# A change to a kernel

A Trainium2 kernel in raw Bass. Each change is traced through the code before it is run; then its result is given, and at the end why.

## The inputs

The reference program's inputs, by name, type and shape:

~~~text
x: float32 [2, 1024, 256]
ctx_1024: float32 [2, 77, 256]
fside_1x16xSxS2_0: float32 [1, 16, 1024, 77]
mask_Bx1x1xS2_ff0: float32 [2, 1, 1, 77]
L0_attn_Wq: float32 [256, 256]
L0_attn_Wk: float32 [256, 256]
L0_attn_Wv: float32 [256, 256]
L0_attn_Wff: float32 [256, 256]
L0_attn_bff: float32 [256]
L0_xattn_Wq: float32 [256, 1024]
L0_xattn_Wk: float32 [256, 1024]
L0_xattn_Wv: float32 [256, 1024]
L0_xattn_Wo: float32 [1024, 256]
L0_xattn_bo: float32 [256]
L0_ffn_ln_g: float32 [256]
L0_ffn_ln_b: float32 [256]
L0_ffn_attn_w: float32 [256, 256]
L0_ffn_attn_b: float32 [256]
L0_ffn_gate_w: float32 [256, 8]
L0_ffn_w1: float32 [8, 256, 1024]
L0_ffn_b1: float32 [8, 1024]
L0_ffn_w2: float32 [8, 1024, 256]
L0_ffn_b2: float32 [8, 256]
L0_ffn_next_w: float32 [256, 256]
L0_ffn_next_b: float32 [256]
L1_attn_adj_rows: int32 [32768]
L1_attn_adj_cols: int32 [32768]
L1_attn_adj_vals: float32 [32768]
L1_attn_wq: float32 [256, 64]
L1_attn_wk: float32 [256, 64]
L1_attn_wv_w: float32 [256, 256]
L1_attn_wv_b: float32 [256]
L1_attn_qkv_w: float32 [256, 1536]
L1_attn_out_w: float32 [512, 256]
L1_attn_out_b: float32 [256]
L1_attn_conv_w: float32 [8, 1, 33, 1]
L1_xattn_Wq: float32 [256, 1024]
L1_xattn_Wk: float32 [256, 1024]
L1_xattn_Wv: float32 [256, 1024]
L1_xattn_Wo: float32 [1024, 256]
L1_ffn_Wg: float32 [8, 256, 256]
L1_ffn_Wu: float32 [8, 256, 256]
L1_ffn_Wd: float32 [8, 256, 256]
L1_ffn_Wr: float32 [256, 8]
L1_ffn_temperature: float32 [1]
~~~

## The kernel

This version passes the check below. Parts that the changes do not touch are left out, as marked.

~~~python
from contextlib import ExitStack
import numpy as np
import concourse.bass as bass
from concourse import mybir
F32 = mybir.dt.float32
F32R = mybir.dt.float32r
BF16 = mybir.dt.bfloat16
I32 = mybir.dt.int32
ALU = mybir.AluOpType
ACT = mybir.ActivationFunctionType
AX = mybir.AxisListType.X
class Signal:
# ... lines 13 to 26 left out
    def wait_ge(self, signal, n):
        self.wait_value(signal, signal.base + n * signal.step)
# ... lines 29 to 76 left out
    def over(self, name, first, skip, shape, dt=F32R):
        return self.nc.alloc_sbuf_tensor_at(name, shape, dt, offset=self.places[first] + skip)
def mm(pe, o, l, r, first=True, last=True):
# ... lines 80 to 99 left out
class Edges:
# ... lines 101 to 114 left out
        self.PL = sb(c, "e_PL", [128, 4])
# ... lines 116 to 192 left out
    def edges_sp(self, sp):
        A = self.K.A
# ... lines 195 to 234 left out
    def lot_dve(self, v, i):
        lot = slice(64 * i, 64 * i + 64)
# ... lines 237 to 278 left out
def stats_dve(K, v, var_dve, sd_act, before):
    SA = K.SA
# ... lines 281 to 294 left out
def stage_a(K, block):
# ... lines 296 to 334 left out
    ou_act, sel_pe, rb_dve, rq_dve, out_pe, out_dve, var_dve, sd_act, norm_done, xn_pe, xn_act = K.signals(11)
    E = K.edges
    ROOTS = (slice(0, 8), slice(8, 12), slice(12, 16))
    U = [(b, g4, qh) for b in range(2) for g4 in range(4) for qh in range(2)]
    def schedule():
# ... lines 340 to 374 left out
        for i in range(8):
            at(8, (9 + 2 * i if i < 4 else 9 + 3 * i), "out", 0, i)
            at(10, 2 * i + 2, "norm", i)
            at(10, 2 * i + 4, "turn", i)
        at(10, 0, "root", 0)
# ... lines 380 to 388 left out
        for u in range(16):
            for n in range(16):
# ... lines 391 to 406 left out
                if u:
                    if n == 3:
                        yield "spread", u - 1
                    if n == 7:
                        yield "recip", u - 1
                    if n == 11:
                        yield "scale", u - 1
# ... lines 414 to 425 left out
        yield "scale", 15
        for i in range(4):
            yield "out", 1, i
        yield "root", 1
        for i in range(4, 8):
            yield "out", 1, i
            yield "norm", 4 + i
            yield "turn", 4 + i
        yield "root", 2
        for i in range(12, 16):
            yield "norm", i
            yield "turn", i
# ... lines 438 to 440 left out
    for job in jobs:
        if job[0] in ("s", "out") or job[:3] == ("prep", 0, 0) or job == ("scale", 15):
            place[job] = 2 * (couples % 2)
            couples += 1
        elif job[0] in ("st", "xt", "prep", "prep_v", "turn", "ctx", "m") or job[0] == "sums":
# ... lines 446 to 456 left out
    def tensor(_):
        free = {}
# ... lines 459 to 461 left out
        for job in jobs:
# ... lines 463 to 471 left out
            elif kind == "prep":
                b, gi, half, which = a
                W = WP[which]
                src = slice(b * 1024 + half * 512, b * 1024 + half * 512 + 512)
# ... lines 476 to 481 left out
            elif kind == "prep_v":
                b, kt = a
                src = slice(b * 1024 + kt * 128, b * 1024 + kt * 128 + 128)
# ... lines 485 to 506 left out
            elif kind == "s":
# ... lines 508 to 514 left out
                for e in range(2):
                    rows = slice(64 * e, 64 * e + 48)
# ... lines 517 to 526 left out
            elif kind == "st":
# ... lines 528 to 533 left out
                rows = slice(64 * e, 64 * e + 64)
# ... lines 535 to 550 left out
            elif job == ("scale", 15):
# ... lines 552 to 555 left out
                free[bk] = (rb_dve, 2)
# ... lines 557 to 569 left out
            elif kind == "turn":
# ... lines 571 to 575 left out
    def vector(_):
# ... lines 577 to 586 left out
        for job in jobs:
            kind, *a = job
            bk = place.get(job)
            if kind == "prep":
                b, gi, half, which = a
                H, L = HL[2 * which], HL[2 * which + 1]
                cols = slice(half * 512, half * 512 + 512)
# ... lines 594 to 617 left out
            elif kind == "recip":
# ... lines 619 to 623 left out
            elif kind == "scale" and a[0] == 15:
# ... lines 625 to 627 left out
                for h in range(2):
                    cols = slice(256 * h, 256 * h + 256)
                    ins = v.e.reciprocal(RB[1][:, cols], bank(bk)[:, cols])
                    v.step(ins, rb_dve)
# ... lines 632 to 644 left out
            elif kind == "root":
                r, = a
                v.wait_ge(sd_act, r + 1)
                v.step(v.e.reciprocal(K.SA[:, ROOTS[r], 8], K.SA[:, ROOTS[r], 9]))
            elif kind == "norm":
                t, = a
                standard(K, v, t, X[:, t, :]).then_inc(*norm_done.up())
    def stack(q, k, part):
# ... lines 653 to 657 left out
        S, parts = ((QS, (0, 1, 0)), (KS, (2, 2, 3)))[part % 2]
        e, r = divmod(part // 2, 3)
        rows = slice(64 * (k % 2) + 32 * e, 64 * (k % 2) + 32 * e + 32)
        dma(q, S[i][64 * e + 16 * r:64 * e + 16 * r + 16, :, :], HL[parts[r]][rows, :]).then_inc(*stack_in[i].up())
    def scalar(_):
        s.wait_ge(eps_pool, 1)
        for job in jobs:
            kind, *a = job
            bk = place.get(job)
            if kind in ("xt", "turn"):
                i, = a
                s.wait_ge(xt_pe if kind == "xt" else xn_pe, i + 1)
                if kind == "turn":
# ... lines 671 to 674 left out
            elif kind == "prep":
                b, gi, half, which = a
                cols = slice(half * 512, half * 512 + 512)
# ... lines 678 to 703 left out
            elif kind == "st":
# ... lines 705 to 711 left out
                s.e.activation(PB[t % NP][:, e, :], bank(bk), ACT.Exp, scale=1.0 / 16).then_inc(*st_act.up())
# ... lines 713 to 725 left out
            elif kind == "root":
                r, = a
                s.wait_ge(var_dve, r + 1)
                s.e.activation(K.SA[:, ROOTS[r], 9], K.SA[:, ROOTS[r], 7], ACT.Sqrt,
                               bias=K.epsc[:, 0:1]).then_inc(*sd_act.up())
    def gpsimd(_):
# ... lines 732 to 745 left out
        for job in jobs:
# ... lines 747 to 761 left out
            elif kind == "scale" and a[0] < 15:
# ... lines 763 to 769 left out
    def sync(_):
# ... lines 771 to 773 left out
        def load(n, W, landed):
            dma(sp, W, A[n].rearrange("(c p) n -> p c n", p=128)).then_inc(*landed.up())
        load_x(0)
        load_x(1)
        load("L0_attn_WqT", WL[0], wq_in)
        load("L0_attn_WkT", WL[1], wk_in)
        load("L0_attn_WvT", WV[:, :, :], wv_in)
# ... lines 781 to 784 left out
        for job in jobs:
# ... lines 786 to 791 left out
            elif kind == "weights":
                for k in (6, 7):
                    sp.wait_ge(stack_in[k % 3], 12 * (k // 3 + 1))
                K.W0.load(sp, A, "k", "L0_xattn_Wk")
                K.W0.load(sp, A, "q", "L0_xattn_Wq")
# ... lines 797 to 828 left out
            elif kind == "recip":
# ... lines 830 to 841 left out
class Weights:
# ... lines 843 to 845 left out
    def load(self, sp, A, which, name):
        if which in "qk":
            W, landed = (self.WQ, self.wq_in) if which == "q" else (self.WK, self.wk_in)
            for k in range(2):
                dma(sp, W[k], A[name][128 * k:128 * k + 128, :]).then_inc(*landed.up())
        else:
            W, landed = (self.WV, self.wv_in) if which == "v" else (self.WO, self.wo_in)
            dma(sp, W, A[name].rearrange("(c p) n -> p c n", p=128)).then_inc(*landed.up())
def stage_ctx(K, block, pre, scale, W, first):
# ... lines 855 to 888 left out
    groups = [slice(0, 6), slice(6, 12), slice(12, 16)]
# ... lines 890 to 892 left out
    def schedule():
# ... lines 894 to 905 left out
        for i in range(16 + lag):
# ... lines 907 to 915 left out
            if first:
                if 6 <= i < 9:
                    yield "xt", 2 * i - 12
                if 1 <= i < 17:
                    yield "turn", i - 1
# ... lines 921 to 925 left out
            else:
# ... lines 927 to 932 left out
                if 1 <= i < 17:
                    yield "turn", i - 1
                if 4 < i < 20 and i % 4 == 1:
                    yield "root", (i - 5) // 4
                if 5 < i < 20 and i % 4 == 2:
                    yield "norm", (i - 6) // 4
# ... lines 939 to 955 left out
    def tensor(_):
        K.behind(pe)
        free = {}
# ... lines 959 to 961 left out
        for job in jobs:
# ... lines 963 to 1026 left out
            elif kind == "turn":
# ... lines 1028 to 1069 left out
    def vector(_):
        K.behind(v)
        for job in jobs:
# ... lines 1073 to 1144 left out
            elif kind == "xt" and first:
                i, = a
                cols = slice(128 * i, 128 * i + 128)
# ... lines 1148 to 1151 left out
            elif kind == "norm":
                q, = a
                four = slice(4 * (q % 2), 4 * (q % 2) + 4)
# ... lines 1155 to 1159 left out
    def scalar(_):
        K.behind(s)
        for job in jobs:
# ... lines 1163 to 1184 left out
            elif kind == "exp":
                i, = a
                ss = SS[i % 2]
                if first:
                    s.wait_ge(sub_dve, 3 * (i + 1))
                    s.e.activation(ss[:, :, :], ss[:, :, :], ACT.Exp, scale=scale).then_inc(*exp_act.up())
# ... lines 1191 to 1196 left out
            elif kind == "turn":
# ... lines 1198 to 1212 left out
            elif kind == "root":
                q, = a
                four = slice(4 * (q % 2), 4 * (q % 2) + 4)
# ... lines 1216 to 1231 left out
    def sync(_):
# ... lines 1233 to 1237 left out
        if first:
            dma(sp, K.ZB[:, :], A["L0_xattn_bo"].rearrange("(o d) -> o d", o=1).broadcast_to([128, 256])).then_inc(*bo_in.up())
            W.load(sp, A, "v", "L0_xattn_Wv")
            W.load(sp, A, "o", "L0_xattn_Wo")
# ... lines 1242 to 1263 left out
        else:
            K.experts.load_router(sp, A)
            for e in range(2):
                K.experts.load(sp, A, e)
    K.run(block, tensor, vector, scalar, gpsimd, sync)
    c.close()
def stage_c(K, block):
    A, X, XT, ident, bank = K.A, K.X, K.XT, K.ident, K.bank
    pe, v, s, g, sp = K.pe, K.dve, K.act, K.pool, K.sp
    E = K.edges
    c = ExitStack()
    sb = K.sb
    NP = 5
    QH = [sb(c, f"c_QH{i}", [128, 512], F32R) for i in range(3)]
    QL = [sb(c, f"c_QL{i}", [128, 512], F32R) for i in range(3)]
    KH = [sb(c, f"c_KH{i}", [128, 1024], F32R) for i in range(2)]
    KL = [sb(c, f"c_KL{i}", [128, 1024], F32R) for i in range(2)]
    MR = [sb(c, f"c_MR{i}", [128, 512], F32R) for i in range(3)]
    ON = sb(c, "c_ON", [128, 128], F32R)
    VV = sb(c, "c_VV", [128, 8, 1024])
    OT = K.OT
    PB = [sb(c, f"c_P{i}", [128, 2, 512]) for i in range(NP)]
    AC = [sb(c, f"c_AC{i}", [128, 2, 512]) for i in range(2)]
    SR = sb(c, "c_SR", [128, 512])
    SQ = sb(c, "c_SQ", [128, 8])
    RQ = sb(c, "c_RQ", [128, 8])
    RB = [sb(c, f"c_RB{i}", [128, 512]) for i in range(2)]
    W0 = K.W0
    MX = sb(c, "c_MX", [128, 2, 2, 4, 2])
    MM = sb(c, "c_MM", [128, 8])
    MT = sb(c, "c_MT", [8, 2, 128], F32R)
    split_w = K.over("c_WS", "LS", 0, [128, 2, 2, 2, 128])
    WS = [[split_w[:, w, part, :, :] for part in range(2)] for w in range(2)]
    XH = [K.coarse[:, k, :] for k in range(2)]
    WOF, WVF = K.fine[0][:, :, :], K.over("c_WVF", "b_WV", 0, [128, 2, 1024])[:, :, :]
    mdram = K.nc.dram_tensor("c_m", [2, 8, 128], F32R, kind="Internal").ap()
    sdram = K.nc.dram_tensor("c_s", [2, 512], F32, kind="Internal").ap()
    rdram = K.nc.dram_tensor("c_r", [128, 8], F32, kind="Internal").ap()
    m_out = [K.landing() for _ in range(2)]
    m_in = [K.landing() for _ in range(2)]
    s_out, s_in, r_out, r_in = [K.landing() for _ in range(4)]
    fill_pool, ws_act, ws_dve = K.signals(3)
    fine_in, wo_in = [K.landing() for _ in range(2)]
    k_pe, kh_act, kl_dve, q_pe, qh_act, ql_dve = K.signals(6)
    smax_pe, smax_dve, mrow_dve, mrow_pe, mt_dve = K.signals(5)
    st_pe, st_act, pv_pe, acc_dve, acc_pool, sum_pe, sr_act, rq_dve, rb_dve, ou_act, ot_pool = K.signals(11)
    xv_pe, xv_act, v_pe, v_act, v_dve = K.signals(5)
# ... lines 1311 to 1319 stand in the diff
        for w in (1, 0):
            yield "coarse", 0, w
            yield "fine", 0, w
        yield "prep_k", 0, 0
        yield "prep_q", 0
        yield "prep_k", 0, 1
        yield "prep_q", 1
        for b in range(2):
            yield "turn_x", b, 0
            for kt in range(8):
                if kt < 7:
                    yield "turn_x", b, kt + 1
                yield "prep_v", b, kt
                if kt < 6:
                    yield "send", 2
                if b == 0:
                    yield "s", 0, kt
                    if kt >= 4:
                        yield "s", 1, kt - 4
            for w in (1, 0):
                yield "coarse", 8 * b + 1, w
                yield "fine", 8 * b + 1, w
            if b:
                yield "fetch", 2
            if b == 0:
                yield "row", 0
                yield "m", 0
            else:
                for t in range(8):
                    yield "out", t
                    if t % 2:
                        yield "send", 1
                yield "root", 0
            for w in range(16 * b, 16 * b + 16):
                first = w == 16 * b
                for n in range(8):
                    yield "st", w, n
                    if n == 5 and w + 1 < W:
                        yield "m", w + 1
                    if w in (16, 17) and n in (2, 3):
                        for t in range(2):
                            yield "norm", 4 * (w - 16) + 2 * (n - 2) + t
                    if w % 2 and w % 16 != 15 and w // 2 + 2 < 16:
                        if n in (2, 3):
                            yield "coarse", w // 2 + 2, 3 - n
                        if n == 4:
                            yield "fine", w // 2 + 2, 1
                            yield "fine", w // 2 + 2, 0
                    if 3 <= n < lead(w) + 3:
                        yield "add", w, n - 3
                    if n - 1 > lead(w):
                        yield "acc", w, n - 1
                    if n == 0 and not first:
                        yield "acc", w - 1, 7
                    if w in (17, 18) and n % 2 == 0:
                        yield "turn", 4 * (w - 17) + n // 2
                    if n == 1 and not first and w - 2 >= 16 * b:
# ... lines 1377 to 1382 stand in the diff
                        continue
                    ahead = w + 1 if n < 4 else w + 2
                    if ahead < W:
                        yield "s", ahead, (n + 3) % 8
                    if n in (1, 7) and w % 2 == 0 and w + 2 < W:
                        yield "prep_k", w // 2 + 1, n // 7
                    if n == 3 - w % 2 * 2 and w + 2 < W:
                        yield "prep_q", w + 2
                    if n > 1:
                        yield "pv", w, n - 3
                    elif not first:
                        yield "pv", w - 1, 6
                        yield "turn_ou", w - 1
                    if n == 5 and not first:
                        yield "sum", w - 1
                    if ahead < W:
# ... lines 1399 to 1405 stand in the diff
            w = 16 * b + 15
            yield "add", w, 5
# ... lines 1408 to 1432 stand in the diff
    def tensor(_):
        K.behind(pe)
        free = {}
        def bank_free(bk):
            if bk in free:
                pe.wait_ge(*free[bk])
        def product(w, P, bk, src):
            b = P // 8
            pe.wait_ge(ws_dve, 2 * P + 2 - w)
            if b:
                pe.wait_ge(fine_in, 2 if P > 8 else 1)
            fine = WVF if P > 8 else WOF
            high, low = WS[w]
            parts = [(W, part, k) for k in range(2) for W, part in (
                (high, XH[k][:, src]), (low, XH[k][:, src]), (high, fine[:, k, src.start - 1024 * b:src.stop - 1024 * b]))]
            for q, (W, part, k) in enumerate(parts):
                ins = mm(pe, bank(bk), W[:, k, :], part, q == 0, q == 5)
            return ins
        for job in jobs:
            kind, *a = job
            if kind == "prep_k":
                P, half = a
                b, p = divmod(P, 8)
                bk = prep_bank(P, True)
                src = slice(b * 1024 + half * 512, b * 1024 + half * 512 + 512)
                bank_free(bk)
                product(1, P, bk, src).then_inc(*k_pe.up())
                free[bk] = (kl_dve, nth[job])
            elif kind == "prep_q":
                w, = a
                b, u = divmod(w, 16)
                p, qh = divmod(u, 2)
                bk = prep_bank(w // 2, False)
                src = slice(b * 1024 + qh * 512, b * 1024 + qh * 512 + 512)
                bank_free(bk)
                product(0, w // 2, bk, src).then_inc(*q_pe.up())
                free[bk] = (ql_dve, w + 1)
            elif kind == "s":
                w, j = a
                P = w // 2
                kh, qt = divmod(j, 4)
                pe.wait_ge(qh_act, w + 1)
                pe.wait_ge(kh_act, 2 * P + kh + 1)
                bank_free(0)
                for h in range(2):
                    rows = slice(64 * h, 64 * h + 64)
                    ins = mm(pe, bank(h), QH[w % 3][rows, qt * 128:qt * 128 + 128],
                             KH[P % 2][rows, 512 * kh:512 * kh + 512])
                ins.then_inc(*smax_pe.up())
                free[0] = (smax_dve, nth[job])
            elif kind == "m":
                w, = a
                pe.wait_ge(mrow_dve, w + 1)
                bank_free(7)
                pe.e.transpose(bank(7)[0:8, 0:128], MM[:, :], ident[:, :]).then_inc(*mrow_pe.up())
                free[7] = (mt_dve, w + 1)
            elif kind == "st":
                w, kt = a
                P, t = w // 2, 8 * w + kt
                bk = 2 + 2 * (t % 2)
                cols = slice(kt * 128, kt * 128 + 128)
                pe.wait_ge(ql_dve, w + 1)
                pe.wait_ge(kl_dve, 2 * P + kt // 4 + 1)
                bank_free(bk)
                bank_free(bk + 1)
                for i, (left, right) in enumerate(((KH[P % 2][:, cols], QH[w % 3]), (KH[P % 2][:, cols], QL[w % 3]),
                                                   (KL[P % 2][:, cols], QH[w % 3]), (ON[:, :], MR[w % 3]))):
                    if i == 3:
                        pe.wait_ge(m_in[w % 2], 2 * (w // 2 + 1))
                    for h in range(2):
                        rows = slice(64 * h, 64 * h + 64)
                        ins = mm(pe, bank(bk + h), left[rows, :], right[rows, :], i == 0, i == 3)
                ins.then_inc(*st_pe.up())
                free[bk] = free[bk + 1] = (st_act, t + 1)
            elif kind == "pv":
                w, kt = a
                b, u = divmod(w, 16)
                p, t = u // 2, 8 * w + kt
                pe.wait_ge(st_act, t + 2)
                pe.wait_ge(v_act, 8 * (b + 1))
                pe.wait_ge(v_dve, 8 * (b + 1))
                if kt == 0:
                    bank_free(6)
                for i in range(2):
                    for h in range(2):
                        ins = mm(pe, bank(6)[64 * h:64 * h + 64, :], VV[:, kt + i, 128 * p + 64 * h:128 * p + 64 * h + 64],
                                 PB[(t + i) % NP][:, h, :], kt + i == 0, kt + i == 7)
                ins.then_inc(*pv_pe.up())
                free[6] = (ou_act, w + 1)
            elif kind == "sum":
                w, = a
                pe.wait_ge(acc_dve, leads(w + 1))
                if not direct(w):
                    pe.wait_ge(acc_pool, 7 * (w + 1) - leads(w + 1))
                bank_free(7)
# ... lines 1528 to 1534 stand in the diff
                bank_free(bk)
                transposed(K, pe, X, 8 * b + kt, bk, xv_pe)
                free[bk] = (xv_act, nth[job])
            elif kind == "prep_v":
                b, kt = a
                xk = halves(K.LS[:, kt % 4, :])
                pe.wait_ge(xv_act, nth[job])
                for h in range(2):
                    bk = 2 + 2 * (kt % 2) + h
                    bank_free(bk)
                    mm(pe, bank(bk), xk[:, 0, :], W0.WV[:, 0, 512 * h:512 * h + 512], True, False)
                    mm(pe, bank(bk), xk[:, 1, :], W0.WV[:, 1, 512 * h:512 * h + 512], False, True).then_inc(*v_pe.up())
                    free[bk] = (v_dve if h else v_act, nth[job])
            elif kind == "out":
                t, = a
                bk = 2 + t % 4
                pe.wait_ge(ot_pool, 16 * (t // 8) + 15 + t % 8 // 4)
                pe.wait_ge(wo_in, 1)
                bank_free(bk)
                for p in range(8):
                    ins = mm(pe, bank(bk)[:, 0:256], OT[:, p, t % 8 * 128:t % 8 * 128 + 128], W0.WO[:, p, :], p == 0, p == 7)
                ins.then_inc(*wo_pe.up())
                free[bk] = (wo_dve, t + 1)
            elif kind == "turn":
                t, = a
                bk = turn_bank(t)
                bank_free(bk)
                pe.wait_ge(norm_done, t + 1)
                transposed(K, pe, X, t, bk, xt_pe)
                free[bk] = (xt_act, t + 1)
    def prep_bank(P, key):
        return 7 if P or key else 6
    def weight(w, P, k):
        return (W0.WQ, W0.WK)[w][k][:, P % 8 * 128:P % 8 * 128 + 128]
    def vector(_):
        K.behind(v)
        for job in jobs:
            kind, *a = job
            if kind == "fine":
                P, w = a
                v.wait_ge(ws_act, 2 * P + 2 - w)
                for k in range(2):
                    ins = tt(v, WS[w][1][:, k, :], weight(w, P, k), WS[w][0][:, k, :].bitcast(F32), ALU.subtract)
                ins.then_inc(*ws_dve.up())
            elif kind == "prep_k":
                P, half = a
                cols = slice(half * 512, half * 512 + 512)
# ... lines 1582 to 1591 left out
                v.e.reduce_max(MX[:, w % 2, :, qt, kh], bank(0, 2).rearrange("p (h n) -> p h n", h=2), AX,
                               negate=True).then_inc(*smax_dve.up())
            elif kind == "add":
                w, more = a
                t = 8 * w + more
                v.wait_ge(st_act, t + 2)
                if more:
                    v.wait_ge(acc_dve, leads(w) + more)
                elif w > 1:
                    v.wait_ge(sum_pe, w - 1)
                tt(v, AC[w % 2][:, :, :], (AC[w % 2] if more else PB[t % NP])[:, :, :], PB[(t + 1) % NP][:, :, :],
                   ALU.add).then_inc(*acc_dve.up())
            elif kind == "row":
                w, = a
                v.wait_ge(smax_dve, nth["s", w, 7])
                if w:
                    v.wait_ge(mrow_pe, w)
                red(v, MM[:, :], MX[:, w % 2, :, :, :].rearrange("p h q k -> p (h q) k"), ALU.min).then_inc(*mrow_dve.up())
            elif kind == "m":
                w, = a
                v.wait_ge(mrow_pe, w + 1)
                if w > 1:
                    v.wait_ge(m_out[w % 2], w // 2)
                v.e.tensor_copy(MT[:, w % 2, :], bank(7)[0:8, 0:128]).then_inc(*mt_dve.up())
            elif kind == "sum" and direct(a[0]):
                w, = a
                v.wait_ge(sum_pe, w + 1)
                v.wait_ge(ot_pool, w - 1)
                v.e.reciprocal(RB[w % 2][:, :], bank(7)).then_inc(*rb_dve.up())
            elif kind == "recip":
                w, = a
                v.wait_ge(s_in, chained(w))
                if chained(w) > 1:
                    v.wait_ge(r_out, chained(w) - 1)
                v.e.reciprocal(RQ[:, :], SQ[:, :]).then_inc(*rq_dve.up())
            elif kind == "prep_v":
                b, kt = a
                v.wait_ge(v_pe, 2 * nth[job])
                if b:
                    v.wait_ge(pv_pe, 64)
                v.e.tensor_copy(VV[:, kt, 512:1024], bank(3 + 2 * (kt % 2))).then_inc(*v_dve.up())
            elif kind == "out":
                t, = a
                v.wait_ge(wo_pe, t + 1)
                tt(v, X[:, t, :], bank(2 + t % 4)[:, 0:256], X[:, t, :], ALU.add).then_inc(*wo_dve.up())
                v.wait_ge(wo_dve, t + 1)
# ... lines 1638 to 1644 stand in the diff
                v.wait_ge(sd_act, r + 1)
                v.step(v.e.reciprocal(K.SA[:, ROOTS[r], 8], K.SA[:, ROOTS[r], 9]))
            elif kind == "norm":
                t, = a
                standard(K, v, t, X[:, t, :]).then_inc(*norm_done.up())
                v.wait_ge(norm_done, t + 1)
                v.step(v.e.bn_stats(K.SA[:, t, 0:6], X[:, t, :]))
                v.e.bn_aggr(K.SA[:, t, 6:8], K.SA[:, t, 0:6]).then_inc(*stat_dve.up())
    def scalar(_):
        K.behind(s)
        for job in jobs:
            kind, *a = job
            if kind == "coarse":
                P, w = a
                if P and w:
                    s.wait_ge(k_pe, 2 * P)
                elif P:
                    s.wait_ge(q_pe, 2 * P)
                if P % 8 == 1:
                    s.wait_ge(v_pe, 16 * (P // 8 + 1))
                for k in range(2):
                    ins = s.e.copy(WS[w][0][:, k, :], weight(w, P, k))
                ins.then_inc(*ws_act.up())
            elif kind == "prep_k":
                P, half = a
                cols = slice(half * 512, half * 512 + 512)
                s.wait_ge(k_pe, nth[job])
                if P > 1:
                    s.wait_ge(st_pe, 16 * (P - 1))
                s.e.copy(KH[P % 2][:, cols], bank(prep_bank(P, True))).then_inc(*kh_act.up())
            elif kind == "prep_q":
                w, = a
                s.wait_ge(q_pe, w + 1)
                if w > 2:
                    s.wait_ge(st_pe, 8 * (w - 2))
                s.e.copy(QH[w % 3][:, :], bank(prep_bank(w // 2, False))).then_inc(*qh_act.up())
            elif kind == "st":
                w, kt = a
                t = 8 * w + kt
                s.wait_ge(st_pe, t + 1)
                if t >= NP:
                    s.wait_ge(pv_pe, (t - NP) // 2 + 1)
                    s.wait_ge(*added(t - NP))
                s.e.activation(PB[t % NP][:, :, :].rearrange("p h n -> p (h n)"), bank(2 + 2 * (t % 2), 2), ACT.Exp,
                               scale=0.125).then_inc(*st_act.up())
            elif kind == "turn_ou":
# ... lines 1691 to 1699 left out
            elif kind == "sum" and not direct(a[0]):
                w, = a
                s.wait_ge(sum_pe, w + 1)
                if chained(w) > 1:
                    s.wait_ge(s_out, 2 * (chained(w) - 1))
                s.e.copy(SR[:, :], bank(7)).then_inc(*sr_act.up())
            elif kind == "turn_x":
                b, kt = a
                s.wait_ge(xv_pe, nth[job])
                if kt < 4:
                    s.wait_ge(q_pe, 16 * b + 2)
                if nth[job] > 4:
                    s.wait_ge(v_pe, 2 * (nth[job] - 4))
                s.e.copy(halves(K.LS[:, kt % 4, :]), halves(bank(6 + kt % 2)[:, 0:256])).then_inc(*xv_act.up())
            elif kind == "prep_v":
                b, kt = a
                s.wait_ge(v_pe, 2 * nth[job] - 1)
                if b:
                    s.wait_ge(pv_pe, 64)
                s.e.copy(VV[:, kt, 0:512], bank(2 + 2 * (kt % 2))).then_inc(*v_act.up())
            elif kind == "root":
                r, = a
                s.wait_ge(var_dve, r + 1)
                s.e.activation(K.SA[:, ROOTS[r], 9], K.SA[:, ROOTS[r], 7], ACT.Sqrt,
                               bias=K.epsc[:, 0:1]).then_inc(*sd_act.up())
            elif kind == "turn":
                t, = a
                s.wait_ge(xt_pe, t + 1)
                s.e.copy(XT[:, :, t * 128:t * 128 + 128], halves(bank(turn_bank(t))[:, 0:256])).then_inc(*xt_act.up())
    def gpsimd(_):
        K.behind(g)
        g.step(g.e.memset(ON[:, :].bitcast(F32), 1.0))
        for i in range(3):
            g.step(g.e.memset(MR[i][:, :].bitcast(F32), 0.0), fill_pool)
        for job in jobs:
            kind, *a = job
            if kind == "send":
                E.send(g, a[0])
            elif kind == "acc":
                w, kt = a
                t = 8 * w + kt
                g.wait_ge(st_act, t + 1)
                g.wait_ge(acc_dve, leads(w + 1))
                g.step(tt(g, AC[w % 2][:, :, :], AC[w % 2][:, :, :], PB[t % NP][:, :, :], ALU.add), acc_pool)
            elif kind == "scale":
                w, = a
                b, u = divmod(w, 16)
# ... lines 1747 to 1753 stand in the diff
                g.step(tt(g, ot, ot, RB[w % 2][:, :], ALU.mult), ot_pool)
    def sync(_):
        K.behind(sp)
        for job in jobs:
            kind, *a = job
            if kind == "m":
                w, = a
                sp.wait_ge(mt_dve, w + 1)
                dma(sp, mdram[w % 2], MT[:, w % 2, :]).then_inc(*m_out[w % 2].up())
                sp.wait_ge(m_out[w % 2], w // 2 + 1)
                sp.wait_ge(fill_pool, 3)
                if w > 2:
                    sp.wait_ge(st_pe, 8 * (w - 2))
                for h in range(2):
                    dma(sp, MR[w % 3][64 * h:64 * h + 1, :],
                        mdram[w % 2][4 * h:4 * h + 4, :].rearrange("j q -> (j q)").rearrange("(o n) -> o n", o=1)).then_inc(
                        *m_in[w % 2].up())
            elif kind == "fetch":
                n, = a
                if n == 1:
                    sp.wait_ge(q_pe, 18)
                    dma(sp, W0.WO, A["L0_xattn_Wo"].rearrange("(c p) n -> p c n", p=128)).then_inc(*wo_in.up())
                else:
                    sp.wait_ge(K.fine_out, 1)
                    if n:
                        sp.wait_ge(v_pe, 32)
                    else:
                        sp.wait_ge(q_pe, 16)
                    dma(sp, WVF if n else WOF, K.fdram).then_inc(*fine_in.up())
            elif kind == "spread":
                w, = a
                sp.wait_ge(sr_act, chained(w))
                for h in range(2):
                    dma(sp, sdram[h:h + 1, :], SR[64 * h:64 * h + 1, :]).then_inc(*s_out.up())
                sp.wait_ge(s_out, 2 * chained(w))
                if chained(w) > 1:
                    sp.wait_ge(rq_dve, chained(w) - 1)
                dma(sp, SQ[:, :], sdram.rearrange("h (p k) -> (h p) k", k=8)).then_inc(*s_in.up())
            elif kind == "recip":
                w, = a
                sp.wait_ge(rq_dve, chained(w))
                dma(sp, rdram, RQ[:, :]).then_inc(*r_out.up())
                sp.wait_ge(r_out, chained(w))
                if w > 1:
                    sp.wait_ge(ot_pool, w - 1)
                for h in range(2):
# ... lines 1800 to 1806 left out
def stage_f(K, block):
# ... lines 1808 to 1812 left out
    AW = sb(c, "f_AW", [128, 2, 256])
# ... lines 1814 to 1824 left out
    aw_in, cr_in, rows_in, nw_in, ahead_in = [K.landing() for _ in range(5)]
# ... lines 1826 to 1832 left out
    SA = K.SA
    by_half = SA[:, :, :].rearrange("p (m e) n -> p m e n", m=2)
    tiles = [e + 8 * m for e in range(8) for m in range(2)]
    LATE = (slice(0, 6), slice(6, 8))
    def schedule():
        for i in range(20):
            if i < 16:
                yield "turn", i
# ... lines 1841 to 1844 left out
        for e in range(8):
# ... lines 1846 to 1855 left out
            if e == 6:
                yield "root", 0
            for m in range(2):
                yield "o", e, m
        yield "root", 1
# ... lines 1861 to 1865 left out
    def tensor(_):
# ... lines 1867 to 1869 left out
        for job in jobs:
            kind, *a = job
            if kind == "turn":
# ... lines 1873 to 1877 left out
            elif kind == "a":
# ... lines 1879 to 1881 left out
                pe.wait_ge(aw_in, 1)
                if t > 1:
                    pe.wait_ge(a_dve, t - 1)
                mm(pe, bank(bk)[:, 0:256], XT[:, 0, 128 * t:128 * t + 128], AW[:, 0, :], True, False)
                mm(pe, bank(bk)[:, 0:256], XT[:, 1, 128 * t:128 * t + 128], AW[:, 1, :], False, True).then_inc(*a_pe.up())
# ... lines 1887 to 1935 left out
    def vector(_):
        K.behind(v)
        def norm(i):
# ... lines 1939 to 1945 left out
        for i in range(3):
            norm(i)
        v.wait_ge(cc_pe, 1)
        v.e.tensor_copy(CC[:, :], bank(0)[:, 0:84]).then_inc(*cc_dve.up())
        norm(3)
        for job in jobs:
            kind, *a = job
            if kind == "a":
# ... lines 1954 to 1961 left out
                if t + 4 < 16:
                    norm(t + 4)
# ... lines 1964 to 1974 left out
            elif kind == "root":
# ... lines 1976 to 2015 left out
        a, b = 8 * m + first, 8 * m + last
        return v.e.tensor_reduce(K.ahead.XL[:, :, 8 * a:8 * b],
                                 XT[:, :, 128 * a:128 * b].rearrange("p c (m l) -> p c m l", l=16), AX, ALU.add)
    def scalar(_):
        K.behind(s)
        s.e.activation(SA[:, :, 9], SA[:, :, 7], ACT.Sqrt, bias=K.epsc[:, 0:1]).then_inc(*sd_act.up())
        s.wait_ge(cc_dve, 1)
        for job in jobs:
            kind, *a = job
            if kind == "turn":
                i, = a
                s.wait_ge(nt_pe, i + 1)
                for k in range(2):
                    s.e.activation(XT[:, k, i * 128:i * 128 + 128], bank(2 + i % 2)[:, 128 * k:128 * k + 128], ACT.Identity,
                                   bias=CC[:, 82 + k:83 + k], scale=CC[:, 80 + k:81 + k]).then_inc(*nt_act.up())
            elif kind == "turn_g":
                t, = a
                s.wait_ge(gt_pe, t + 1)
                s.e.copy(GT[:, :, t * 128:t * 128 + 128], halves(bank(6 + t % 2)[:, 0:256])).then_inc(*gt_act.up())
            elif kind == "h":
                e, f = a
                n = 8 * e + f
                s.wait_ge(h_pe, n + 1)
                if e > 1:
                    s.wait_ge(y_pe, 2 * (e - 1))
                s.e.activation(HT[e % 2][:, f, :], bank(f % 3)[:, 0:256], ACT.Gelu,
                               bias=CC[:, 8 * e + f:8 * e + f + 1]).then_inc(*h_act.up())
            elif kind == "o":
                e, m = a
                i = e + 8 * m
                s.wait_ge(o_dve, 2 * e + m + 1)
                s.e.activation(TM[:, i % 4, :], TM[:, i % 4, :], ACT.Gelu).then_inc(*gelu_act.up())
            elif kind == "root":
                r, = a
                es = LATE[r]
                s.wait_ge(var_dve, r + 1)
                s.e.activation(by_half[:, :, es, 9], by_half[:, :, es, 7], ACT.Sqrt, bias=K.epsc[:, 0:1]).then_inc(*root_act.up())
            elif kind == "xt":
                n, = a
                i = tiles[n]
                s.wait_ge(xt_pe, n + 1)
                s.e.copy(XT[:, :, i * 128:i * 128 + 128], halves(bank(xt_bank(n))[:, 0:256])).then_inc(*xt_act.up())
    def gpsimd(_):
        K.behind(g)
        K.edges.send(g, 44)
    def sync(_):
# ... lines 2062 to 2072 stand in the diff
            if e > 1:
                sp.wait_ge(y_pe, 2 * (e - 1))
            dma(sp, W1[e % 2][:, :, :], A["L0_ffn_w1"][e].rearrange("(c p) n -> p c n", p=128)).then_inc(*w1_in[e % 2].up())
            dma(sp, W2[e % 2][:, :, :], A["L0_ffn_w2"][e].rearrange("(c p) n -> p c n", p=128)).then_inc(*w2_in[e % 2].up())
            if e == 1:
                load("L0_ffn_next_w", NW[:, :, :], nw_in)
            if e == 3:
                K.ahead.load(sp, A, ahead_in)
    K.run(block, tensor, vector, scalar, gpsimd, sync)
    c.close()
class Ahead:
    def __init__(self, K, c):
        sb = K.sb
        self.WA = sb(c, "d_WA", [128, 2, 1536])
        self.WOUT = sb(c, "d_WOUT", [128, 4, 256])
        self.WVW = sb(c, "d_WVW", [128, 2, 256])
        self.WQK = sb(c, "d_WQK", [128, 2, 128])
        self.TT = sb(c, "d_TT", [128, 8, 160])
        self.VBB = sb(c, "d_VBB", [128, 256])
        self.OBB = sb(c, "d_OBB", [128, 256])
        self.XL = sb(c, "d_XL", [128, 2, 128])
        self.K = K
    def load(self, sp, A, landed):
        for name, W in (("L1_attn_qkv_w", self.WA[:, :, :]), ("L1_attn_wv_w", self.WVW[:, :, :]),
                        ("L1_attn_out_w", self.WOUT[:, :, :]), ("L1_attn_wq", self.WQK[:, :, 0:64]),
                        ("L1_attn_wk", self.WQK[:, :, 64:128])):
            dma(sp, W, A[name].rearrange("(c p) n -> p c n", p=128)).then_inc(*landed.up())
        dma(sp, self.TT[:, :, :], A["conv_toeplitz"]).then_inc(*landed.up())
        dma(sp, self.VBB[:, :], row(self.K, "L1_attn_wv_b")).then_inc(*landed.up())
        dma(sp, self.OBB[:, :], row(self.K, "L1_attn_out_b")).then_inc(*landed.up())
def stage_d(K, block, W1, tiles):
    A, X, XT, bank = K.A, K.X, K.XT, K.bank
    pe, v, s, g, sp = K.pe, K.dve, K.act, K.pool, K.sp
    adj = K.edges.adj
    H = K.ahead
    WA, WOUT, WVW, WQK, TT, VBB, OBB, XL = [t[:, :, :] for t in (H.WA, H.WOUT, H.WVW, H.WQK, H.TT)] + [
        H.VBB[:, :], H.OBB[:, :], H.XL[:, :, :]]
    c = ExitStack()
    sb = K.sb
    VV = sb(c, "d_VV", [128, 8, 512])
    EN = sb(c, "d_EN", [128, 16, 256])
    VB = sb(c, "d_VB", [128, 16, 256])
    al = sb(c, "d_al", [128, 2, 8])
    c2 = ExitStack()
    AJ = sb(c2, "d_AJ", [128, 8, 1024])
    ET = sb(c2, "d_ET", [128, 2, 1024])
# ... lines 2119 to 2242 left out
    def tensor(_):
        K.behind(pe)
        free = {}
# ... lines 2246 to 2248 left out
        def product(o, left, right, done):
            for p in range(4):
                for h in range(2):
                    rows = slice(64 * h, 64 * h + 64)
                    ins = mm(pe, o[rows, p, :], left[rows, p, :], right[rows, p, :])
            ins.then_inc(*done.up())
        for job in jobs:
# ... lines 2256 to 2275 left out
            elif kind == "a2":
                pe.wait_ge(l_act, 2)
                for bp in range(8):
                    b, p = divmod(bp, 4)
                    for h in range(2):
                        rows = slice(64 * h, 64 * h + 64)
# ... lines 2282 to 2408 left out
            elif kind == "o":
# ... lines 2410 to 2413 left out
                for h in range(2):
                    rows = slice(64 * h, 64 * h + 64)
# ... lines 2416 to 2465 left out
    def vector(_):
# ... lines 2467 to 2469 left out
        for h in range(2):
            rows = slice(64 * h, 64 * h + 64)
            v.e.tensor_copy(M["I4"][rows, :, :],
                            K.ident[rows, 64 * h:64 * h + 64].unsqueeze(1).broadcast_to([64, 4, 64])).then_inc(*i4_dve.up())
        for job in jobs:
# ... lines 2475 to 2480 left out
            elif kind == "l":
# ... lines 2482 to 2484 left out
                for h in range(2):
                    rows = slice(64 * h, 64 * h + 64)
# ... lines 2487 to 2612 left out
    def scalar(_):
        K.behind(s)
        for job in jobs:
# ... lines 2616 to 2621 left out
            elif kind == "l":
                w, = a
                s.wait_ge(l_pe, w + 1)
                s.e.activation(LL[w][:, :, :], bank(w).rearrange("p (a n) -> p a n", a=4), ACT.Copy,
                               scale=1.0 / 16 if w else 1.0 / 128).then_inc(*l_act.up())
# ... lines 2627 to 2633 left out
            elif kind == "m":
                w, k = a
                s.wait_ge(m_pe, nth[job])
                s.e.activation(MM[w][:, k, :], bank(bk), ACT.Copy, scale=1.0 if w else 0.125).then_inc(*m_act.up())
# ... lines 2638 to 2641 left out
            elif kind == "zT":
                it, = a
                s.wait_ge(zT_pe, it + 1)
                s.e.activation(M["zT"][:, :, :], high(1), ACT.Copy, scale=0.25).then_inc(*zT_act.up())
# ... lines 2646 to 2682 left out
    def gpsimd(_):
# ... lines 2684 to 2687 left out
        for h in range(2):
            rows = slice(64 * h, 64 * h + 64)
# ... lines 2690 to 2695 left out
    def sync(_):
        K.behind(sp)
        sp.wait_ge(m_pe, 4)
        W1.load(sp, A, "o", "L1_xattn_Wo")
# ... lines 2700 to 2706 left out
        W1.load(sp, A, "v", "L1_xattn_Wv")
        sp.wait_ge(e_pe, 8)
        W1.load(sp, A, "k", "L1_xattn_Wk")
        W1.load(sp, A, "q", "L1_xattn_Wq")
# ... lines 2711 to 2714 left out
def stage_gate(K, block, EN, VB, al):
# ... lines 2716 to 2735 left out
    def vector(_):
        K.behind(v)
        def roots(k):
            tiles = slice(8 * k, 8 * k + 8)
# ... lines 2740 to 2775 left out
    def scalar(_):
        K.behind(s)
        for i in range(16):
# ... lines 2779 to 2781 left out
            s.e.activation(sg, VB[:, i, :], ACT.Sigmoid, scale=al[:, 1, i % 8:i % 8 + 1]).then_inc(*sig_act.up())
            s.wait_ge(sig_act, i + 1)
            s.e.activation(sg, sg, ACT.Square).then_inc(*sq_act.up())
        for k in range(2):
            tiles = slice(8 * k, 8 * k + 8)
            s.wait_ge(var_dve, k + 1)
            s.e.activation(SA[:, tiles, 9], SA[:, tiles, 7], ACT.Sqrt, bias=K.epsc[:, 0:1]).then_inc(*sd_act.up())
            if k == 0:
                s.wait_ge(rs_dve, 1)
                for i in range(8):
                    s.e.activation(X[:, i, :], X[:, i, :], ACT.Identity, bias=NM[:, i:i + 1],
                                   scale=SA[:, i, 8:9]).then_inc(*x_act.up())
# ... lines 2794 to 2811 left out
class Experts:
# ... lines 2813 to 2822 left out
    def load(self, sp, A, e):
        for w, n in enumerate(("L1_ffn_Wg", "L1_ffn_Wu", "L1_ffn_Wd")):
            dma(sp, self.raw[e % 2][:, w, :, :], A[n][e].rearrange("(c p) n -> p c n", p=128)).then_inc(*self.w_in[e % 2].up())
# ... lines 2826 to 2834 left out
def stage_h(K, block, out):
# ... lines 2836 to 2858 left out
    def schedule():
# ... lines 2860 to 2867 left out
        for n in range(33):
# ... lines 2869 to 2887 left out
            if n == 26:
                yield "norm", 0
        yield "norm", 1
# ... lines 2891 to 2961 left out
    def vector(_):
        K.behind(v)
        for job in jobs:
# ... lines 2965 to 3012 left out
            elif kind == "norm":
# ... lines 3014 to 3029 left out
    def scalar(_):
        K.behind(s)
        for job in jobs:
# ... lines 3033 to 3042 left out
            elif kind == "bumps":
# ... lines 3044 to 3046 left out
                s.e.activation(r3("w"), r3("dist"), ACT.Exp, scale=-1.0 / 0.1).then_inc(*w_act.up())
                s.e.activation(r3("fb"), r3("dist"), ACT.Exp, scale=-1.0 / 0.3).then_inc(*fb_act.up())
# ... lines 3049 to 3060 left out
            elif kind == "norm":
# ... lines 3062 to 3066 left out
                if k:
                    s.wait_ge(nm_dve, 1)
                    for i in (13, 15):
                        s.e.activation(X[:, i, :], X[:, i, :], ACT.Identity, bias=NM[:, i - 12:i - 11],
                                       scale=SA[:, i, 8:9]).then_inc(*x_act.up())
# ... lines 3072 to 3076 left out
    def sync(_):
        K.behind(sp)
        for e in range(2, 8):
            sp.wait_ge(wl_dve, split["split_w", e - 2, 2])
            Q.load(sp, A, e)
# ... lines 3082 to 3141 left out
def kernel(**inputs):
# ... lines 3143 to 3146 left out
    for name in inputs:
        if name in _UNUSED:
            continue
        if name == "L1_attn_conv_w":
# ... lines 3151 to 3156 left out
            A["conv_toeplitz"] = nc.dram_tensor("in_conv", a.shape, F32, kind="ExternalInput").ap()
# ... lines 3158 to 3166 left out
        A[key] = nc.dram_tensor(f"in_{key}", a.shape, mybir.dt.from_np(a.dtype), kind="ExternalInput").ap()
# ... lines 3168 to 3171 left out
~~~

## The check

Each version is built for the chip and then run in the instruction-level simulator with its race detector on. The run must end, and the outputs must be finite and agree with the reference within bounds. A version can fail by a data race, a semaphore race, a deadlock, NaN or inf, wrong values, a read of memory that it has not written, or a refusal by the build. The simulator fills memory that was never written with NaN and refuses most reads of bytes that still belong to an earlier tile.

## Change 1, to the kernel above

~~~diff
--- before.py
+++ after.py
@@ -1311,9 +1311,9 @@
     wo_pe, wo_dve, var_dve, sd_act, norm_done, stat_dve, xt_pe, xt_act = K.signals(8)
     W = 32
     def direct(w):
-        return w % 16 == 15
+        return w % 16 == 15 or w == 30
     def lead(w):
-        return 7 if direct(w) else 2
+        return 7 if w % 16 == 15 else 2
     def leads(w):
         return sum(map(lead, range(w)))
     def schedule():
@@ -1377,6 +1377,8 @@
                         yield "recip", w - 2
                     if n == 4 and not first and w - 2 >= 16 * b:
                         yield "scale", w - 2
+                    if n == 7 and w == 31:
+                        yield "scale", 30
                     if n == 6 and w in (13, 15):
                         yield "fetch", w // 14
                     if n % 2 == 0:
@@ -1399,7 +1401,7 @@
                         yield "s", ahead, (n + 4) % 8
                     if n == 3 and w + 1 < W:
                         yield "row", w + 1
-                    if n == 7 and not first:
+                    if n == 7 and not first and not direct(w - 1):
                         yield "spread", w - 1
                     if n in (1, 3, 5):
                         yield "send", 1
@@ -1408,25 +1410,31 @@
             yield "add", w, 6
             yield "pv", w, 6
             yield "turn_ou", w
-            yield "recip", w - 1
+            if b:
+                yield "out", 8
+            else:
+                yield "recip", w - 1
             yield "sum", w
-            yield "scale", w - 1
+            if not b:
+                yield "scale", w - 1
             yield "scale", w
-        for i in range(12):
-            if i < 8:
-                yield "out", 8 + i
-            if i in (3, 7):
-                yield "root", 1 + i // 4
-            if i >= 4:
-                yield "norm", 4 + i
-                yield "turn", 4 + i
-    ROOTS = (slice(0, 8), slice(8, 12), slice(12, 16))
+        for t in range(9, 18):
+            if t < 16:
+                yield "out", t
+            if t < 17:
+                yield "root", t - 8
+                yield "norm", t - 1
+            if t > 9:
+                yield "turn", t - 2
+    ROOTS = (slice(0, 8), *(slice(t, t + 1) for t in range(8, 16)))
     def turn_bank(t):
         return 7 if t < 8 else 6 + t % 2
     jobs = list(schedule())
     nth = numbered(jobs)
     def chained(w):
-        return w + 1 - (w + 1) // 16
+        return w + 1 - directs(w)
+    def directs(w):
+        return sum(map(direct, range(w + 1)))
     def added(t):
         w, n = divmod(t, 8)
         return (acc_dve, leads(w) + max(n, 1)) if n <= lead(w) else (acc_pool, 7 * w - leads(w) + n - lead(w))
@@ -1528,7 +1536,7 @@
                 for h in range(2):
                     ins = mm(pe, bank(7)[64 * h:64 * h + 64, :], K.onesf[:, 0:64], AC[w % 2][:, h, :])
                 ins.then_inc(*sum_pe.up())
-                free[7] = (rb_dve, w // 16 + 1) if direct(w) else (sr_act, chained(w))
+                free[7] = (rb_dve, directs(w)) if direct(w) else (sr_act, chained(w))
             elif kind == "turn_x":
                 b, kt = a
                 bk = 6 + kt % 2
@@ -1638,7 +1646,7 @@
                 v.step(tt(v, X[:, t, :], X[:, t, :], K.ZB[:, :], ALU.add))
                 v.step(v.e.bn_stats(K.SA[:, t, 0:6], X[:, t, :]))
                 ins = v.e.bn_aggr(K.SA[:, t, 6:8], K.SA[:, t, 0:6])
-                if t in (7, 11, 15):
+                if t >= 7:
                     ins.then_inc(*var_dve.up())
             elif kind == "root":
                 r, = a
@@ -1747,7 +1755,7 @@
                 p, qh = divmod(u, 2)
                 ot = OT[:, p, qh * 512:qh * 512 + 512]
                 if direct(w):
-                    g.wait_ge(rb_dve, b + 1)
+                    g.wait_ge(rb_dve, directs(w))
                 else:
                     g.wait_ge(r_in, 2 * chained(w))
                 g.wait_ge(ou_act, w + 1)
@@ -2062,11 +2070,11 @@
         K.behind(sp)
         def load(name, W, landed):
             dma(sp, W, A[name].rearrange("(c p) n -> p c n", p=128)).then_inc(*landed.up())
-        load("L0_ffn_attn_w", AW[:, :, :], aw_in)
         dma(sp, CR[0:64, :], A["L0_ffn_b1"].rearrange("e (f p) -> (e f) p", p=128)).then_inc(*cr_in.up())
         dma(sp, CR[64:80, :], A["L0_ffn_b2"].rearrange("e (f p) -> (e f) p", p=128)).then_inc(*cr_in.up())
         dma(sp, CR[80:82, :], A["L0_ffn_ln_g"].rearrange("(f p) -> f p", p=128)).then_inc(*cr_in.up())
         dma(sp, CR[82:84, :], A["L0_ffn_ln_b"].rearrange("(f p) -> f p", p=128)).then_inc(*cr_in.up())
+        load("L0_ffn_attn_w", AW[:, :, :], aw_in)
         dma(sp, AB[:, :], row(K, "L0_ffn_attn_b")).then_inc(*rows_in.up())
         dma(sp, NBB[:, :], row(K, "L0_ffn_next_b")).then_inc(*rows_in.up())
         for e in range(8):
~~~

### Trace

1. Hunks in order.
 - `direct` gains w == 30, and `lead` is rewritten on `w % 16 == 15`, so its values stay as before (buffers AC, RB, SR; bank 7).
 - A new job `scale 30` comes at w 31, n 7 (Pool, OT, RB[0], ot_pool).
 - `spread` is dropped for direct windows (SR, SQ, sdram, s_out, s_in).
 - The tail of `b` = 1 replaces `recip 30` with `out 8`, and the later outs, roots, norms and turns become one tile each (banks 2 to 7, var_dve, sd_act, norm_done). ROOTS becomes nine slices.
 - `chained` now uses the new `directs`.
 - `free[7]` after `sum` uses `directs(w)`.
 - The var_dve increment is made for every t >= 7.
 - Pool's scale waits for `directs(w)` on rb_dve.
 - stage_f issues the AW load after the CR loads.

2. Counts of `directs` and `chained`. directs(14) = 0, directs(15) = 1, directs(29) = 1, directs(30) = 2, directs(31) = 3. chained(14) = 15, chained(16) = 16, chained(29) = 29. The old formula gives 29 for w 29 as well. rb_dve is incremented in the DVE job `sum`, whose guard is `direct(a[0])`, so it reaches 1, 2, 3 for w 15, 30, 31. The Pool waits match these values. The ACT branch `not direct` makes no sr_act increment for 30, and neither spread nor recip is issued for it. At w 31, n 1, `recip w - 2` is recip 29, so window 29 is still served. The chain counts agree.

3. Which accumulation feeds the sum of window 30? lead(30) = 2, so DVE makes two adds, (30,0) and (30,1). Pool makes the rest: `if n - 1 > lead(w): yield "acc", w, n - 1` gives acc 3 to 6 at n 4 to 7, and `if n == 0 and not first: yield "acc", w - 1, 7` puts acc (30,7) at w 31, n 0. The Pool instruction writes `AC[w % 2]`, which is AC[0]. Window 15 or 31 has lead 7, so DVE does every addition there and Pool does none.

4. What does PE wait for before it reads AC[0] in sum 30? The code is `pe.wait_ge(acc_dve, leads(w + 1))`, then `if not direct(w): pe.wait_ge(acc_pool, 7 * (w + 1) - leads(w + 1))`. leads(31) = 7 + 30*2 = 67, and acc_dve at 67 covers only the DVE adds of window 30. Since direct(30) is now true, the acc_pool wait for 217 - 67 = 150 is skipped. So PE waits explicitly for no Pool add of window 30. The question is whether another chain covers it.

5. PE jobs just before sum 30, at w 31, n 5: `st 31,5`, `pv 31,2`, then the sum.
 - st 31,5 has t = 253 and banks 4 and 5. `free` for them was set by t = 251 to (st_act, 252).
 - pv 31,2 has t = 250 and waits for st_act at t + 2 = 252.
 - Both mean that the exp of t = 251 is done. On ACT that exp waits for `added(t - NP)` = added(246), which is w 30, n 6. With n > lead this gives acc_pool at 210 - 65 + 6 - 2 = 149 (leads(30) = 65).
 Pool's adds up to (30,6) are therefore ordered before sum 30. The add (30,7) is number 150. Only the exp of t = 252 (31,4) waits for it, through added(247), and no PE wait up to the sum needs st_act 253.

6. Other chains into PE before the sum.
 - bank_free(7): the last bank 7 user before it is `m 31`, emitted at w 30, n 5. Its free is (mt_dve, 32), a DVE copy of the transposed maxima, which precedes the window 31 work and waits for nothing from acc (30,7).
 - prep_k and prep_q need w + 2 < W, so neither exists at w 30 or 31, and `s` needs ahead < 32, so none exists at w 31.
 - m_in[1] comes from SP after `st_pe, 8 * (w - 2)`, with no acc_pool wait.
 - At w 31, n 1, pv 30,6 waits for st_act 248 and v_act. pv 31,0 waits for st_act 250 and for ou_act 31 on bank 6. The lines of turn_ou on ACT are left out. The job is an evacuation of bank 6 into OT placed after pv 30,6, and the printed scale consumes it through ou_act. No printed line gives it an acc_pool wait.
 - K.behind acts only at the start of the stage.
 Nothing printed orders Pool's read-modify-write of AC[0] for (30,7) with PE's matmul read `AC[w % 2][:, h, :]`.

7. Is the overlap real or only nominal? acc (30,7) can start after st_act 248 and after Pool's earlier adds, since `g.step` keeps them in series. Each is a two-input tensor_tensor over 1024 fp32, and the Trainium skill's GPSIMD page puts such an op at about 2.6 cycles an element, so about 2 µs. PE is held to add 149 at the earliest, and add 150 follows that one directly. The sum could thus begin while add 150 is still writing. If so, its denominator may lack the term of key tile 7. Even on a schedule where the add is early, no semaphore orders the pair, which a race detector can report.

8. RB[0] by DVE in sum 30: `v.wait_ge(ot_pool, w - 1)` asks for 29, so scale 28, the previous reader of RB[0], is done. The DMA recip that fills RB[0] for 28 was waited for by scale 28. RB[1] in sum 31 waits for ot_pool 30, which is scale 29. That holds.

9. Deadlock in the new tail: out 8 waits for ot_pool 16 + 15 + 0 = 31, thus scale 30, emitted at w 31, n 7 after sum 30. Scale 30 needs rb_dve 2, produced by DVE job sum 30 at n 5. None of these waits for out 8 or sum 31. On DVE out 8 stands before sum 31, and wo_pe 9 comes from PE's out 8, ahead of sum 31 on PE too. There is no cycle. out 9 to 11 read OT columns of qh 0 as well, and out 12 waits for ot_pool 32.

10. Roots: var_dve counts tile 7 as 1, tile 8 as 2, up to tile 15 as 9. Root r waits for r + 1, and r = 1 covers slice 8:9, which matches. At t = 9 the loop gives out 9, root 1, norm 8. At t = 16 it gives root 8, norm 15, turn 14, and at t = 17 turn 15. sd_act follows in the same order. Turn banks 6 and 7 start behind ou_act 32 and rb_dve 3. These pass.

11. stage_f: aw_in and cr_in are separate landings, and the `a` job waits for aw_in 1. Moving the load changes no count.

12. Weighing: the tail, the counters and the load order hold. The one fault is `if not direct(w)` guarding the acc_pool wait. It was sound while direct meant lead 7, but it drops the wait for window 30, whose adds 3 to 7 are Pool's. Adds up to 6 are ordered by accident through ACT, and (30,7) is not. The forecast is a data race on AC[0] between Pool's acc (30,7) and PE's sum 30. Wrong values would only follow from it.

Verdict before the run: it fails with a data race (chance of passing: 5 in 100).

### Result

The version failed with a data race.

~~~text
RaceCondition: Single-core race (core 0)
READ(c_AC0) without proper synchronization with prior op WRITE(c_AC0) which is Pool instruction #694, but this READ is only synchronized with Pool instructions through #693.
Prior Instruction I-17531 :  PL TensorTensor wait:S[s31]>=264 out=[dt.float32@c_AC0_set:[[1024, 128], [1, 1024]]] in=[dt.float32@c_AC0_set:[[1024, 128], [1, 1024]], dt.float32@c_P2_set:[[1024, 128], [1, 1024]]] op=AluOpType.add  update:S[s34]++1
Current Instruction I-13460 :  PE Matmult wait:S[s36]>=45 out=[dt.float32@PS_set+3584:[[4096, 64], [1, 512]]] in=[dt.float32@c_AC0_set:[[1024, 128], [1, 512]], dt.float32@onesf_set:[[128, 128], [1, 64]]] start_tensor_calc=True stop_tensor_calc=True tile_size=(128, 64) tile_position=(0, 0) 
~~~

## Trying a fix

Steps 4 to 6 found it: Pool #694, the WRITE to c_AC0 with update S[s34]++1, is acc (30,7); the PE Matmult reading c_AC0 is sum 30, synchronized only through #693, acc (30,6). A repair must restore acc_pool 150, choosing by `lead` rather than `direct`.

~~~diff
--- before.py
+++ after.py
@@ -1531,5 +1531,5 @@
                 w, = a
                 pe.wait_ge(acc_dve, leads(w + 1))
-                if not direct(w):
+                if lead(w) < 7:
                     pe.wait_ge(acc_pool, 7 * (w + 1) - leads(w + 1))
                 bank_free(7)
~~~

Window 30 again waits for all 150 Pool adds; windows 15 and 31 still skip the wait. Add 150 needs st_act 248 and acc_dve 67, both issued before sum 30, so no cycle appears. The other printed uses of `direct` choose who consumes the sum and stay right. The remaining risk is the rebuilt tail, which the race hid: eight roots, scale 30 ahead of out 8, and the left-out lines of turn_ou and norm. The printed counts agree there. Chance of passing: 88 in 100.

The patched version passed the check.

The patched version, not run on a chip, passed, so the wait cures the race and sum 30 keeps its direct reciprocal. "must restore acc_pool 150" is too strong: moving all of window 30's adds to DVE, with adds 5 and 6 put into its schedule, could also serve (not run). The forecast counts norm among left-out lines; stage_c's norm job is printed, and the body of `standard` is left out.

## Why change 1 failed

The rule is the one in the Trainium skill's overview: engines run in parallel and are ordered only through semaphores, so a read of what another engine wrote needs a wait that reaches the last write before it, directly or through a chain of waits. In the passing kernel only windows 15 and 31 were direct. Both have lead 7 and no Pool adds, so skipping the Pool wait lost nothing. A chip would be exposed too, since the sum could miss part of key tile 7 (not run).

The trace in hindsight. Steps 4 and 5 decided it: the skipped wait, and the indirect order that stops one Pool add short.

Two statements are false. Step 1 says that the later outs, roots, norms and turns "become one tile each": the removed lines already yield `out`, `norm` and `turn` by single tiles, and only the later roots go from four tiles to one. Step 6 says "the last bank 7 user before it is `m 31`". At w 30, n 5 the schedule yields `m 31` first and `sum 29` later, so the last user is sum 29 and the wait is (sr_act, 29), not (mt_dve, 32). The ACT copy that makes this increment waits for sum_pe 30 and s_out 56, and neither needs acc (30,7), so the finding stands.

Step 6 also rested on the left-out turn_ou lines, and step 7 on the left-out body of `g.step`. The message settles the first doubt: no chain covered the last add. The pass of the patched version supports steps 8 to 11, in the simulator only.

To carry over. When a predicate that used to imply two facts (here a reciprocal taken directly, and all adds on DVE) is widened for one of them, check every wait it guards against the other, and count which engine makes the last write before the read.
